# A change to a kernel

A Trainium2 kernel in raw Bass. Each change is traced through the code before it is run; then its result is given, and at the end why.

## The inputs

From the reference program:

~~~python
kernel_name = 'mk_conv_attn_hybrid_d2_conv_nchw768_r2_216f9c'
~~~

The reference program's inputs, by name, type and shape:

~~~text
x: float32 [8, 384, 32, 32]
L0_conv_proj_w: float32 [384, 384, 3, 3]
L0_conv_proj_b: float32 [384]
L0_conv_off_w: float32 [18, 384, 3, 3]
L0_conv_off_b: float32 [18]
L0_conv_mask_w: float32 [9, 384, 3, 3]
L0_conv_mask_b: float32 [9]
L0_conv_gamma: float32 [384]
L0_conv_beta: float32 [384]
L1_attn_w_qkv: float32 [384, 1152]
L1_attn_w_ln: float32 [384]
L1_attn_w_proj: float32 [384, 384]
L1_ffn_Wq: float32 [384, 384]
L1_ffn_bq: float32 [384]
L1_ffn_Wk: float32 [384, 384]
L1_ffn_bk: float32 [384]
L1_ffn_Wv: float32 [384, 384]
L1_ffn_bv: float32 [384]
L1_ffn_Wr: float32 [384, 12]
L1_ffn_br: float32 [12]
L1_ffn_Wo: float32 [384, 384]
L1_ffn_bo: float32 [384]
L1_ffn_ln_g: float32 [384]
L1_ffn_ln_b: float32 [384]
~~~

## The kernel

This version passes the check below. Parts that the changes do not touch are left out, as marked.

~~~python
from contextlib import ExitStack
import numpy as np
import concourse.bass as bass
from concourse import mybir
from concourse.alu_op_type import AluOpType as ALU
ACT = mybir.ActivationFunctionType
AX = mybir.AxisListType
F32 = mybir.dt.float32
BF16 = mybir.dt.bfloat16
U32 = mybir.dt.uint32
P = 128
BATCH, C, SIDE = 8, 384, 32
PIX = SIDE * SIDE
CH = C // P
TAPS = 9
TILES = PIX // P
BLOCKS = BATCH * TILES
GROUP = 4
# ... lines 19 to 24 left out
LEAD = SIDE + 1
IMG_ROWS = PIX + LEAD
HEADS, HD = 12, 32
KEPT = 6
# ... lines 29 to 50 left out
    before = np.arange(HEADS)[None, :] < np.arange(HEADS)[:, None]
# ... lines 52 to 54 left out
        "before": np.tile(before.astype(f), (P, 1, 1)),
# ... lines 56 to 63 left out
class Chain:
    def __init__(self, eng, sem, base):
        self.eng, self.sem, self.base, self.n = eng, sem, base, 0
    def step(self, ins, apart=False):
        self.n += 1
        ins.then_inc(self.sem, 1)
        self.eng.wait_ge(self.sem, self.base + self.n)
        if apart:
            self.eng.nop(nofuse=True)
def build(nc, io):
# ... lines 74 to 77 left out
    with ExitStack() as whole:
        def sem(name):
            return whole.enter_context(nc.semaphore(name))
        def sb(stack, name, shape, dt=F32):
            return stack.enter_context(nc.sbuf_tensor(name, [P] + shape, dt))
        def bank(stack, name, dt=F32, width=512):
            return stack.enter_context(nc.psum_tensor(name, [P, width], dt))
        ident = sb(whole, "ident", [P])
        neg_half = sb(whole, "neg_half", [BLOCKS])
        token_stats = sb(whole, "token_stats", [BLOCKS, 2])
        token_rstd = sb(whole, "token_rstd", [BLOCKS])
# ... lines 89 to 99 left out
def offsets_and_table(nc, io, sem, sb, bank, x_img, table, ident, tap_index, corner_w, neg_half, y):
    NOUT = 3 * TAPS
    with ExitStack() as mem:
# ... lines 103 to 107 left out
        tok = [sb(mem, f"a_tok{u}", [TILES, C]) for u in range(2)]
# ... lines 109 to 118 left out
        rstd = sb(mem, "a_rstd", [CH])
        shift = sb(mem, "a_shift", [CH])
# ... lines 121 to 124 left out
        base = sb(mem, "a_base", [TILES, 2 * TAPS])
# ... lines 126 to 156 left out
        with nc.Block() as block:
            @block.sync
            def _(sp):
# ... lines 160 to 171 left out
                for s, d in enumerate(CORNER_SHIFT):
                    for first, many in ((0, LEAD - d), (LEAD - d + PIX, d)):
                        if many:
                            sp.dma_start(img_rows[first:first + many, :, s * C:(s + 1) * C],
                                         tok[0][0:many]).then_inc(gaps_filled, 16)
                def turn(j, u, more):
# ... lines 178 to 180 left out
                    for s, d in enumerate(CORNER_SHIFT):
                        first = (2 * j + u) * IMG_ROWS + LEAD - d
                        dst = table[bass.ds(first, PIX), s * C:(s + 1) * C].rearrange("(t p) c -> p t c", p=P)
                        sp.dma_start(dst, tok[u][:]).then_inc(table_written[u], 16)
# ... lines 185 to 192 left out
            def _(pool):
                nc.gpsimd.memset(tok[0][:], 0.0).then_inc(cleared, 1)
                nc.gpsimd.memset(neg_half[:], -0.5).then_inc(cleared, 1)
# ... lines 196 to 199 left out
                with pool.Fori(0, BATCH) as n:
                    pool.wait_ge(var_ready, n + 1)
                    nc.gpsimd.tensor_tensor(rstd[:], gvar[:], neg_half[:, 0:CH], ALU.pow).then_inc(rstd_ready, 1)
            @block.vector
            def _(dve):
# ... lines 205 to 211 left out
                def front(j, u):
# ... lines 213 to 224 left out
                    nc.vector.tensor_tensor(stat[:, :, 1], stat[:, :, 1], mv[:, :, 1], ALU.add).then_inc(stats_ready, 1)
# ... lines 226 to 229 left out
                    nc.vector.tensor_scalar(gvar[:], gvar[:], 1e-5, None, ALU.add).then_inc(var_ready, 1)
# ... lines 231 to 233 left out
                    nc.vector.scalar_tensor_tensor(norm_shift[u][:], gstat[:, :, 0], -1.0, rstd[:], ALU.mult,
                                                   ALU.mult).then_inc(norm_ready, 1)
                    assert c.n == 7
                def back(j, u):
# ... lines 238 to 240 left out
                    for i in range(TILES):
                        dve.wait_ge(tp_ready, TILES * n + i + 1)
                        nc.vector.tensor_copy(tok[u][:, i], tps[i % 2][:, 0:C]).then_inc(tp_free, 1)
# ... lines 244 to 272 left out
                    for g in range(2):
                        for a in range(2):
                            for b in range(2):
                                rows = slice(g * GROUP, (g + 1) * GROUP)
# ... lines 277 to 291 left out
            def _(act):
                act.wait_ge(cleared, 5)
                def front(j, u):
# ... lines 295 to 297 left out
                    for o in range(CH):
                        img = x_in[u][:, o].rearrange("p (h w) -> p h w", w=SIDE)
                        for dx in range(3):
                            to, fro, width = max(0, 1 - dx), max(0, dx - 1), SIDE - abs(dx - 1)
                            last = nc.scalar.activation(
                                xpad[u][:, dx, o, 1:1 + SIDE, to:to + width], img[:, :, fro:fro + width], ACT.Identity,
                                bias=norm_shift[u][:, o:o + 1], scale=norm_scale[u][:, o:o + 1])
# ... lines 305 to 359 left out
def deform_conv(nc, io, sem, sb, bank, table, ident, tap_index, corner_w, y, conv_stats):
    STEPS = 2 * TAPS
    TURN = STEPS * GROUP
    SLOTS = 4
    with ExitStack() as mem:
# ... lines 365 to 386 left out
        with nc.Block() as block:
# ... lines 388 to 406 left out
            def _(dve):
# ... lines 408 to 427 left out
                with dve.Fori(0, BATCH) as n:
                    for t in range(TURN):
                        s, i = divmod(t, GROUP)
                        g, k = divmod(s, TAPS)
                        if t % (TURN // 2) == 0:
                            dve.wait_ge(mixed, TURN * n + t + 1)
                            nc.vector.tensor_copy(index[1 - g][:], tap_index[:, bass.ds(2 * n + g + 1, 1)]).then_inc(
                                index_ready, 1)
                            nc.vector.tensor_copy(weight[:], corner_w[:, bass.ds(2 * n + g, 1)]).then_inc(gchain, 1)
# ... lines 437 to 451 left out
            def _(act):
                with act.Fori(0, BATCH) as n:
                    for t in range(TURN):
                        s, i = divmod(t, GROUP)
                        if i == 0:
                            act.wait_ge(sampled_free, STEPS * n + s + 1)
# ... lines 458 to 465 left out
            def _(pe):
                pe.wait_ge(consts, 32)
                def product(n, s):
# ... lines 469 to 471 left out
                    pe.wait_ge(evacuated, GROUP * (STEPS * n + s + 1))
# ... lines 473 to 496 left out
def batch_norm_gelu(nc, io, sem, sb, bank, x_img, ident, neg_half, y, conv_stats, token_stats, token_rstd):
    WIDE = GROUP * P
    with ExitStack() as mem:
# ... lines 500 to 505 left out
        rstd = sb(mem, "c_rstd", [CH])
        scale = sb(mem, "c_scale", [CH])
        shift = sb(mem, "c_shift", [CH])
        tst = sb(mem, "c_tst", [GROUP, 6])
        tmv = sb(mem, "c_tmv", [GROUP, 2])
# ... lines 511 to 526 left out
        with nc.Block() as block:
# ... lines 528 to 536 left out
            def _(pool):
                pool.wait_ge(var_ready, 1)
                nc.gpsimd.tensor_tensor(rstd[:], var[:], neg_half[:, 0:CH], ALU.pow).then_inc(rstd_ready, 1)
                with pool.Fori(0, BATCH) as n:
                    for u in range(2):
                        pool.wait_ge(act_ready, 2 * n + u + 1)
                        pool.wait_ge(x_loaded[u], 16 * (n + 1))
                        nc.gpsimd.tensor_tensor(x_in[u][:], x_in[u][:], act_out[u][:], ALU.add).then_inc(summed, 1)
                pool.wait_ge(token_var, 1)
                nc.gpsimd.tensor_tensor(token_rstd[:], tvar[:], neg_half[:], ALU.pow).then_inc(token_done, 1)
            @block.vector
            def _(dve):
# ... lines 549 to 556 left out
                nc.vector.tensor_scalar(var[:], mv[:, :, 1], 1e-5, None, ALU.add).then_inc(var_ready, 1)
# ... lines 558 to 560 left out
                nc.vector.tensor_tensor(shift[:], beta[:], shift[:], ALU.subtract).then_inc(coef_ready, 1)
                with dve.Fori(0, BATCH) as n:
                    for u in range(2):
                        for i in range(GROUP):
                            count = TILES * n + u * GROUP + i
                            blk = bass.ds(count, 1)
                            c = Chain(dve, lchain, 3 * count)
                            dve.wait_ge(transposed, count + 1)
# ... lines 569 to 575 left out
                nc.vector.tensor_scalar(tvar[:], token_stats[:, :, 1], 1e-5, None, ALU.add).then_inc(token_var, 1)
            @block.scalar
            def _(act):
                act.wait_ge(coef_ready, 1)
                with act.Fori(0, BATCH) as n:
                    for u in range(2):
                        act.wait_ge(summed, 2 * n + u + 1)
                        act.nop(nofuse=True)
                        for o in range(CH):
                            last = nc.scalar.activation(
                                act_out[u][:, o].rearrange("p (b q) -> p b q", q=P),
                                y[:, bass.ds(TILES * n + u * GROUP, GROUP), o], ACT.Gelu,
                                bias=shift[:, o:o + 1], scale=scale[:, o:o + 1])
                        last.then_inc(act_ready, 1)
            @block.tensor
            def _(pe):
                with pe.Fori(0, BATCH) as n:
                    for u in range(2):
                        pe.wait_ge(summed, 2 * n + u + 3)
                        for i in range(GROUP):
                            count = TILES * n + u * GROUP + i
                            pe.wait_ge(tps_free, count + 1)
# ... lines 598 to 601 left out
def block_attention(nc, io, sem, sb, bank, ident, neg_half, y, tokens, token_stats, token_rstd):
    SCALE = 1.0 / float(np.sqrt(np.float32(HD)))
    with ExitStack() as mem:
# ... lines 605 to 633 left out
        tmv = sb(mem, "d_tmv", [1, 2])
# ... lines 635 to 639 left out
        h_ready = sem("d_h_ready")
# ... lines 641 to 668 left out
        with nc.Block() as block:
            @block.sync
            def _(sp):
# ... lines 672 to 677 left out
                with sp.Fori(0, BLOCKS) as n:
                    sp.wait_ge(out_done, n + 2)
                    sp.dma_start(tokens[n], y[:, bass.ds(n, 1)].rearrange("p n o q -> p (n o q)")).then_inc(stored, 16)
                sp.wait_ge(stored, 16 * BLOCKS)
            @block.gpsimd
            def _(pool):
                pool.wait_ge(consts, 16 * CONSTS)
                nc.gpsimd.tensor_tensor(rot_a[:], rot_a[:], w_ln[:, 0], ALU.mult).then_inc(tables, 1)
                nc.gpsimd.tensor_tensor(rot_b[:], rot_b[:], w_ln[:, 1], ALU.mult).then_inc(tables, 1)
# ... lines 687 to 689 left out
                with pool.Fori(0, BLOCKS) as n:
                    pool.wait_ge(ms_ready, n + 1)
                    nc.gpsimd.tensor_tensor(rqk[:], ms[:], neg_half[:, 0:2], ALU.pow).then_inc(rqk_ready, 1)
                    for w in range(2):
                        pool.wait_ge(parts, 2 * n + w + 1)
                        nc.gpsimd.tensor_tensor(qk[:, w], part_a[:, w], part_b[:, w], ALU.add).then_inc(rotated, 1)
                pool.wait_ge(token_var, 1)
                nc.gpsimd.tensor_tensor(token_rstd[:], tvar[:], neg_half[:], ALU.pow).then_inc(token_done, 1)
            @block.vector
            def _(dve):
# ... lines 700 to 704 left out
                def front_norm(n):
                    blk = bass.ds(n, 1)
                    dve.wait_ge(qkt_ready, n + 1)
                    nc.vector.tensor_scalar(h[:], y[:, blk].rearrange("p n o q -> p (n o q)"),
                                            token_stats[:, blk, 0], token_rstd[:, blk], ALU.subtract,
                                            ALU.mult).then_inc(h_ready, 1)
                def front_rotate(n):
                    dve.wait_ge(squared, n + 1)
                    nc.vector.tensor_scalar(ms[:], ssq[:], 1.0 / C, 1e-6, ALU.mult, ALU.add).then_inc(ms_ready, 1)
# ... lines 714 to 725 left out
                def back_top(n):
# ... lines 727 to 732 left out
                    nc.vector.tensor_scalar(neg_top[:], top[:], -SCALE, None, ALU.mult).then_inc(top_ready, 1)
                def back_rest(n):
                    blk = bass.ds(n, 1)
# ... lines 736 to 740 left out
                    nc.vector.reciprocal(inv[:], psum[:]).then_inc(bchain, 1)
# ... lines 742 to 744 left out
                    nc.vector.tensor_tensor(mixed[:].rearrange(hd, d=HD), b_s[3][:, 0:C].rearrange(hd, d=HD),
                                            inv[:].unsqueeze(2).to_broadcast([P, HEADS, HD]),
                                            ALU.mult).then_inc(mixed_ready, 1)
                    dve.wait_ge(out_psum, n + 1)
                    tok = y[:, blk].rearrange("p n o q -> p (n o q)")
                    nc.vector.tensor_tensor(tok, tok, b_s[1][:, 0:C], ALU.add).then_inc(bchain, 1)
# ... lines 751 to 765 left out
                nc.vector.tensor_scalar(tvar[:], token_stats[:, :, 1], 1e-5, None, ALU.add).then_inc(token_var, 1)
            @block.scalar
            def _(act):
# ... lines 769 to 784 left out
                def back_exp(n):
                    act.wait_ge(top_ready, n + 1)
                    for head in range(HEADS):
                        c, r = divmod(head, 4)
                        last = nc.scalar.activation(prob[:, head], b_s[r][:, c * P:(c + 1) * P], ACT.Exp,
                                                    bias=neg_top[:, head:head + 1], scale=SCALE,
# ... lines 791 to 815 left out
            def _(pe):
# ... lines 817 to 821 left out
                def front_h(n):
                    pe.wait_ge(h_ready, n + 1)
# ... lines 824 to 838 left out
                def back_scores(n, u):
                    pe.wait_ge(qkt_ready, n + 2)
                    pe.wait_ge(out_done, n + 1)
                    for c in range(CH):
                        for r in range(4):
                            rows = slice(HD * r, HD * (r + 1))
# ... lines 845 to 889 left out
def head_attention(nc, io, sem, sb, bank, out_img, tokens, ident, neg_half, token_stats, token_rstd):
# ... lines 891 to 893 left out
    SCALE = 1.0 / float(np.sqrt(np.float32(HD)))
    HALF = PIX // 2
    STEPS = TILES
    LAST = BATCH - 1
    STACKS = 3
    UNITS = 2 * STEPS
    F32R = mybir.dt.float32r
    NEXT_TILES = [[0], [1, 2], [3], [4], [5], [6], [7], []]
    ROW_STEP = [4, 7]
    PREP = [("w", 0), ("w", 1), ("w", 2), ("bias", 0), ("w", 3), ("wbv", 4), ("v", 0), ("v", 1),
# ... lines 904 to 922 stand in the diff
    class Fills:
        def __init__(self, n, tail, prep):
            if n is None:
                self.base = 0
            elif tail:
                self.base = 2 * PREPS + BOTH * (n - 1)
                if isinstance(n, int) and n == BATCH:
                    self.base += TAILS - BOTH
            else:
                self.base = PREPS
            self.order = ordered(tail, prep)
        def of(self, fill):
            return self.base + self.order.index(fill) + 1
    with ExitStack() as mem:
# ... lines 937 to 942 left out
        rows = sb(mem, "e_rows", [3, C])
        slot_of = sb(mem, "e_slot_of", [WIDE])
        head_of = sb(mem, "e_head_of", [CH, HEADS])
        before = sb(mem, "e_before", [HEADS, HEADS])
# ... lines 947 to 952 stand in the diff
        mean_b = sb(mem, "e_mean_b", [CH, P])
        logit = sb(mem, "e_logit", [HEADS])
        beats = sb(mem, "e_beats", [HEADS, HEADS])
        ties = sb(mem, "e_ties", [HEADS, HEADS])
# ... lines 957 to 963 left out
        bias = [sb(mem, f"e_bias{u}", [KEPT]) for u in range(2)]
        bv_kept = sb(mem, "e_bv_kept", [WIDE])
        v = [sb(mem, f"e_v{u}", [TILES, KEPT, 2 * HD]) for u in range(2)]
        high = sb(mem, "e_high", [HALF], F32R)
        low = sb(mem, "e_low", [HALF], F32R)
        stack = [sb(mem, f"e_stack{i}", [2, PIX], F32R) for i in range(STACKS)]
        part_top = sb(mem, "e_part_top", [TILES, 2])
        top = sb(mem, "e_top", [TILES])
        prob = [sb(mem, f"e_prob{i}", [HALF]) for i in range(4)]
        den = sb(mem, "e_den", [HALF])
        ctx = [sb(mem, f"e_ctx{u}", [SIDES, PIX]) for u in range(2)]
# ... lines 975 to 980 stand in the diff
        tmv = [sb(mem, f"e_tmv{i}", [2]) for i in range(2)]
        zvar = [sb(mem, f"e_zvar{i}", [1]) for i in range(2)]
        zrstd = [sb(mem, f"e_zrstd{i}", [1]) for i in range(2)]
        fin = [sb(mem, f"e_fin{i}", [CH, P]) for i in range(2)]
        b_next = [bank(mem, f"e_next{f}") for f in range(2)]
        b_s = [bank(mem, f"e_s{f}") for f in range(2)]
        b_acc = [bank(mem, f"e_acc{i}") for i in range(2)]
        b_x = bank(mem, "e_x")
        b_z = bank(mem, "e_z")
# ... lines 990 to 996 stand in the diff
        mean_ready = sem("e_mean_ready")
        select_ready = sem("e_select_ready")
        qk_psum = sem("e_qk_psum")
        high_ready = sem("e_high_ready")
        split_done = sem("e_split_done")
        stacked = [sem(f"e_stacked{i}") for i in range(STACKS)]
# ... lines 1003 to 1008 left out
        prob_ready = sem("e_prob_ready")
        prob_used = sem("e_prob_used")
        den_ready = sem("e_den_ready")
# ... lines 1012 to 1026 stand in the diff
        STACK_DMA = 16 * 12
        img_tokens = tokens.rearrange("(b t) p c -> b p t c", t=TILES)
        def head(n, s):
            return KEPT * n + s
        def stacked_count(n, s):
            return STACK_DMA * (2 * n + s // STACKS + 1)
        def turns(eng, turn):
            turn(0, 0, tail=False)
# ... lines 1035 to 1037 left out
            turn(LAST, 1, prep=False)
        with nc.Block() as block:
            @block.sync
            def _(sp):
                def load_image(n):
                    sp.dma_start(tok[:], img_tokens[n]).then_inc(tok_loaded, 16)
                def stack_up(n, s):
                    g, k = head(n, s), s % STACKS
                    sp.wait_ge(split_done, g + 1)
                    sp.nop(nofuse=True)
                    if not isinstance(g, int) or g >= STACKS:
                        sp.wait_ge(s_psum, UNITS * (g - STACKS + 1))
                        sp.nop(nofuse=True)
                    for w, order in enumerate(((high, high, low), (high, low, high))):
                        for at, src in enumerate(order):
                            for f in range(2):
                                part = slice(HD * (2 * w + f), HD * (2 * w + f + 1))
                                sp.dma_start(
                                    stack[k][HD * at:HD * (at + 1), w, f * HALF:(f + 1) * HALF].bitcast(F32),
                                    src[part].bitcast(F32)).then_inc(stacked[k], 16)
                def load_tile(n, k):
                    sp.wait_ge(z_ready, TILES * n + k + 1)
                    sp.nop(nofuse=True)
                    sp.dma_start(t_tok[k % 2][:], img_tokens[n, :, k]).then_inc(t_tok_loaded[k % 2], 16)
                def store(n, k):
                    sp.wait_ge(fin_ready, TILES * n + k + 1)
                    sp.nop(nofuse=True)
# ... lines 1065 to 1081 stand in the diff
                            load_image(n + 2)
                for dst, name in ((w_t, "w_t"), (w_o, "w_o"), (w_r, "w_r"), (b_r, "b_r"), (b_qk, "b_qk"), (b_v, "b_v"),
                                  (rows, "rows"), (slot_of, "slot_of"), (head_of, "head_of"), (before, "before")):
                    sp.dma_start(dst[:], io[name]).then_inc(consts, 16)
                load_image(0)
                sp.wait_ge(h_ready, TILES)
                load_image(1)
                stack_up(0, 0)
                stack_up(0, 1)
                turn(0, tail=False)
                with sp.Fori(1, LAST - 1) as n:
# ... lines 1093 to 1170 stand in the diff
                dve.sem_inc(part_ready, 2)
                dve.sem_inc(prob_ready, 2)
                dve.sem_inc(prob_used, 4)
                dve.sem_inc(acc_free, 2)
                dve.sem_inc(z_ready, 2)
# ... lines 1176 to 1186 stand in the diff
                    c.step(nc.vector.tensor_tensor(logit[:], b_z[:, 0:HEADS], b_r[:], ALU.add))
                    dve.sem_inc(z_free, 1)
                    square = [P, HEADS, HEADS]
                    mine = logit[:].unsqueeze(2).to_broadcast(square)
# ... lines 1191 to 1193 left out
                    c.step(nc.vector.tensor_tensor(ties[:], ties[:], before[:], ALU.mult))
                    c.step(nc.vector.tensor_tensor(beats[:], beats[:], ties[:], ALU.add))
                    c.step(nc.vector.reduce_sum(rank[:], beats[:], AX.X))
                    c.step(nc.vector.tensor_scalar(keep[:], rank[:], KEPT - 0.5, None, ALU.is_lt))
                    c.step(nc.vector.tensor_tensor(keep[:], keep[:], logit[:], ALU.add))
# ... lines 1199 to 1211 left out
                def mean(n, u, count):
                    dve.wait_ge(z_free, count.of(("h", TILES - 1)) + 1)
                    nc.vector.reduce_sum(mean_h[:], h_t[u][:], AX.X).then_inc(rchain, 1)
                    dve.wait_ge(rchain, n + 1)
                    nc.vector.tensor_scalar(mean_b[:], mean_h[:].unsqueeze(2).to_broadcast([P, CH, P]), 1.0 / PIX, None,
                                            ALU.mult).then_inc(mean_ready, 1)
                def take(n, u, fill, count):
                    kind, k = fill
                    if kind == "bias":
                        dve.wait_ge(z_full, count.of(fill))
                        for w in range(2):
                            part = slice(2 * HD * w, 2 * HD * (w + 1))
# ... lines 1224 to 1226 left out
                    elif kind == "v":
                        dve.wait_ge(z_full, count.of(fill))
                        nc.vector.tensor_tensor(
                            v[u][:, 2 * k:2 * k + 2, :, 0:HD],
                            b_z[:, 0:2 * WIDE].rearrange("p (t s d) -> p t s d", t=2, d=HD),
                            bv_kept[:].rearrange("p (s d) -> p s d", d=HD).unsqueeze(1).to_broadcast([P, 2, KEPT, HD]),
                            ALU.add).then_inc(z_free, 1)
                    elif kind == "logit":
                        router(n, count)
                    elif kind == "out":
                        i = k % 2
                        dve.wait_ge(hb_ready, TILES * n + k + 1)
                        dve.wait_ge(z_full, count.of(fill))
                        c = Chain(dve, tchain, 3 * (TILES * n + k))
                        c.step(nc.vector.tensor_tensor(z[i][:], b_z[:, 0:C], hb[i][:], ALU.add))
                        dve.sem_inc(z_free, 1)
# ... lines 1243 to 1248 stand in the diff
                    nc.vector.scalar_tensor_tensor(low[:], b_x[:], bias[u][:, s:s + 1], high[:], ALU.add,
                                                   ALU.subtract).then_inc(split_done, 1)
                def maxima(n, s, t):
                    g = head(n, s)
                    if t % 4 == 0:
                        half = t // 4
                        if s or not isinstance(n, int) or n:
# ... lines 1256 to 1260 left out
                def join(n, s, half):
                    g = head(n, s)
                    dve.wait_ge(part_ready, UNITS * g + 8 * (half + 1) + 2)
                    part = slice(4 * half, 4 * half + 4)
# ... lines 1265 to 1275 stand in the diff
                        part = slice(2 * HD * f, 2 * HD * f + HD)
                        last = nc.vector.tensor_tensor(ctx[u][to, s // 3, f * HALF:(f + 1) * HALF],
                                                       b_acc[s % 2][part], den[part], ALU.mult)
                    last.then_inc(acc_free, 1)
                def turn(n, u, tail=True, prep=True):
                    count = Fills(n, tail, prep)
                    for s in range(KEPT):
                        for c in range(STEPS):
                            if s + 1 < KEPT or prep:
                                at = (n, s + 1) if s + 1 < KEPT else (n + 1, 0)
                                for t in NEXT_TILES[c]:
                                    maxima(*at, t)
                                if c in ROW_STEP:
                                    join(*at, ROW_STEP.index(c))
                            if c == 0 and s + 2 < KEPT:
# ... lines 1291 to 1300 stand in the diff
                            if prep and s == 1 and c == 0:
                                mean(n + 1, 1 - u, count)
                first = Fills(None, False, True)
                for f in first.order:
                    if f[0] == "logit":
                        mean(0, 0, first)
                    take(0, 0, f, first)
# ... lines 1308 to 1311 left out
                        join(0, 0, t // 4)
                split(0, 1, 0)
                turns(dve, turn)
                divide(LAST, KEPT - 1, 1)
# ... lines 1316 to 1321 stand in the diff
                    kind, k = fill
                    if kind in ("h", "w", "wbv", "wo", "turned"):
                        act.wait_ge(z_full, count.of(fill))
                    if kind == "h":
                        nc.scalar.activation(h_t[u][:, :, k * P:(k + 1) * P],
                                             b_z[:, 0:C].rearrange("p (o q) -> p o q", q=P), ACT.Copy).then_inc(z_free, 1)
                    elif kind == "w":
# ... lines 1329 to 1331 left out
                    elif kind == "wbv":
                        nc.scalar.activation(w_kept[u][:, 2 * k], b_z[:, 0:WIDE], ACT.Copy)
                        nc.scalar.activation(bv_kept[:], b_z[:, WIDE:2 * WIDE], ACT.Copy).then_inc(z_free, 1)
                    elif kind == "wo":
                        nc.scalar.activation(wo_kept[u][0:LOT, k], b_z[0:LOT, 0:C], ACT.Copy).then_inc(z_free, 1)
                    elif kind == "turned":
                        act.wait_ge(written[k % 2], 16 * (TILES // 2 * n + k // 2 + 1))
                        nc.scalar.activation(fin[k % 2][:], b_z[:, 0:C].rearrange("p (o q) -> p o q", q=P),
# ... lines 1340 to 1345 stand in the diff
                    if s:
                        act.wait_ge(stacked[(s - 1) % STACKS], stacked_count(n, s - 1))
                    elif not isinstance(n, int) or n:
                        act.wait_ge(stacked[(KEPT - 1) % STACKS], stacked_count(n - 1, KEPT - 1))
                    nc.scalar.activation(high[:], b_x[:], ACT.Identity, bias=bias[u][:, s:s + 1]).then_inc(high_ready, 1)
                def row(n, s, half):
                    g = head(n, s)
                    act.wait_ge(row_psum, 2 * g + half + 1)
                    nc.scalar.activation(stack[s % STACKS][96:97, 0, half * HALF:(half + 1) * HALF], b_x[96:97],
                                         ACT.Copy).then_inc(row_ready, 1)
                def exponentials(n, s, c):
                    for f in range(2):
# ... lines 1358 to 1360 left out
                        nc.scalar.activation(prob[(2 * c + f) % 4][:], b_s[f][:], ACT.Exp, scale=SCALE).then_inc(
                            prob_ready, 1)
                def denominators(n, s):
# ... lines 1364 to 1366 left out
                    for f in range(2):
                        last = nc.scalar.activation(den[2 * HD * f:2 * HD * f + HD],
                                                    b_acc[s % 2][2 * HD * f + HD:2 * HD * (f + 1)], ACT.Copy)
                    last.then_inc(den_ready, 1)
                def turn(n, u, tail=True, prep=True):
                    count = Fills(n, tail, prep)
                    for s in range(KEPT):
                        for c in range(STEPS):
                            if c == 0 and s + 2 < KEPT:
                                project(n, s + 2, u)
                            elif c == 0 and prep:
                                project(n + 1, s + 2 - KEPT, 1 - u)
                            if c == 1 and s:
# ... lines 1380 to 1396 stand in the diff
                    row(0, 0, half)
                project(0, 1, 0)
# ... lines 1399 to 1410 stand in the diff
                    if kind == "h":
                        pe.wait_ge(h_ready, TILES * n + k + 1)
                        for o in range(CH):
                            last = nc.tensor.transpose(b_z[:, o * P:(o + 1) * P], h[k % 2][:, o * P:(o + 1) * P], ident[:])
                    elif kind == "logit":
# ... lines 1416 to 1419 left out
                    elif kind in ("w", "wbv"):
# ... lines 1421 to 1449 left out
                    elif kind == "out":
                        if k == 0:
                            pe.wait_ge(acc_free, KEPT * (n + 1) + 2)
# ... lines 1453 to 1455 left out
                    elif kind == "turned":
                        pe.wait_ge(z_ready, TILES * n + k + 3)
                        for o in range(CH):
                            last = nc.tensor.transpose(b_z[:, o * P:(o + 1) * P], z[k % 2][:, o * P:(o + 1) * P], ident[:])
                    last.then_inc(z_full, 1)
# ... lines 1461 to 1473 left out
                def next_scores(n, s, t):
# ... lines 1475 to 1477 left out
                    for f in range(2):
                        i = UNITS * g + 2 * t + f
                        pe.wait_ge(part_ready, i + 1)
                        nc.tensor.matmul(b_next[f][:], stack[k][0:96, 0, t * P:(t + 1) * P],
                                         stack[k][0:96, 1, f * HALF:(f + 1) * HALF], start=True, stop=True).then_inc(
                            next_psum, 1)
                def rows_of(n, s, half, first=False):
                    g = head(n, s)
                    pe.wait_ge(top_ready, 2 * g + half + 1)
                    pe.wait_ge(split_done, g + 1 if first else g + 2)
# ... lines 1488 to 1494 left out
                def scores(n, s, c):
                    k = s % STACKS
                    for f in range(2):
                        i = UNITS * head(n, s) + 2 * c + f
                        pe.wait_ge(prob_ready, i + 1)
                        nc.tensor.matmul(b_s[f][:], stack[k][0:97, 1, c * P:(c + 1) * P],
                                         stack[k][0:97, 0, f * HALF:(f + 1) * HALF], start=True, stop=True).then_inc(
# ... lines 1502 to 1512 left out
                def turn(n, u, tail=True, prep=True):
                    count = Fills(n, tail, prep)
                    for s in range(KEPT):
                        following = (n, s + 1) if s + 1 < KEPT else (n + 1, 0)
                        for c in range(STEPS):
# ... lines 1518 to 1530 left out
                            elif c == 0:
                                pe.wait_ge(row_ready, 2 * (head(n, s) + 1))
# ... lines 1533 to 1538 left out
                first = Fills(None, False, True)
# ... lines 1540 to 1552 left out
def kernel(**inputs):
# ... lines 1554 to 1585 left out
    arrays["rows"] = _np.tile(_np.stack([a["L1_ffn_bo"], a["L1_ffn_ln_g"], a["L1_ffn_ln_b"]]), (P, 1, 1))
# ... lines 1587 to 1597 left out
~~~

## The check

Each version is built for the chip and then run in the instruction-level simulator with its race detector on. The run must end, and the outputs must be finite and agree with the reference within bounds. A version can fail by a data race, a semaphore race, a deadlock, NaN or inf, wrong values, a read of memory that it has not written, or a refusal by the build. The simulator fills memory that was never written with NaN and refuses most reads of bytes that still belong to an earlier tile. The race detector takes semaphore waits and drains, with what follows from them, as order. Queue order serves between TensorE's matmuls and transposes, except in the row-tile case below; on another engine it does not order a compute instruction's write after an earlier compute instruction's read, whatever the distance. It also counts as data races, when nothing orders them, two engines on one PSUM bank and 32-partition quadrant, reads included; two matmuls from different row tiles of one tiling mode into one bank and quadrant; and two Pool instructions in which different Q7 cores both read or both write the same 16 partitions, the cores being counted from each operand's start partition. A wait on an engine's compute instruction covers its earlier compute instructions. Most reads of SBUF or PSUM bytes last written under another tensor's name are refused, padding included.

## Change 1, to the kernel above

~~~diff
--- before.py
+++ after.py
@@ -904,19 +904,22 @@
             ("v", 2), ("v", 3), ("wo", 0), ("wo", 1)]
     def fills(s, c, tail, prep):
         out = []
-        if tail and c in (0, 4):
-            k = 2 * (s - 1) + c // 4 - 1
+        if tail and c in (0, 4) and 1 <= s <= 4:
+            out.append(("out", 2 * (s - 1) + c // 4))
+        if tail and c in (3, 7):
+            k = 2 * (s - 1) + (c + 1) // 4 - 2
             if 0 <= k < TILES:
                 out.append(("turned", k))
-        if tail and c in (1, 5) and 1 <= s <= 4:
-            out.append(("out", 2 * (s - 1) + c // 4))
         if prep and s == 0:
             out.append(("h", c))
-        if prep and s == 1 and c == 3:
+        if prep and s == 1 and c == 5:
             out.append(("logit", 0))
-        if prep and 2 <= s <= 4 and c % 4 >= 2:
-            out.append(PREP[4 * (s - 2) + 2 * (c // 4) + c % 4 - 2])
+        if prep and 2 <= s <= 4 and c % 4 in (1, 2):
+            out.append(PREP[4 * (s - 2) + 2 * (c // 4) + c % 4 - 1])
         return out
+    def residual_of(s, c):
+        k = 2 * s if c == 7 else 2 * s - 1
+        return k if c in (3, 7) and 0 <= k < TILES else None
     def ordered(tail, prep):
         return [f for s in range(KEPT) for c in range(STEPS) for f in fills(s, c, tail, prep)]
     PREPS, BOTH, TAILS = (len(ordered(*kind)) for kind in ((False, True), (True, True), (True, False)))
@@ -947,6 +950,8 @@
         tok = sb(mem, "e_tok", [TILES, C])
         img_mean = sb(mem, "e_img_mean", [TILES])
         img_rstd = sb(mem, "e_img_rstd", [TILES])
+        img_shift = sb(mem, "e_img_shift", [TILES])
+        minus_one = sb(mem, "e_minus_one", [HALF])
         h = [sb(mem, f"e_h{t}", [C]) for t in range(2)]
         h_t = [sb(mem, f"e_h_t{u}", [CH, PIX]) for u in range(2)]
         mean_h = sb(mem, "e_mean_h", [CH])
@@ -975,6 +980,7 @@
         t_tok = [sb(mem, f"e_t_tok{i}", [C]) for i in range(2)]
         t_mean = sb(mem, "e_t_mean", [TILES])
         t_rstd = sb(mem, "e_t_rstd", [TILES])
+        t_shift = sb(mem, "e_t_shift", [TILES])
         hb = [sb(mem, f"e_hb{i}", [C]) for i in range(2)]
         z = [sb(mem, f"e_z{i}", [C]) for i in range(2)]
         tst = sb(mem, "e_tst", [6])
@@ -990,7 +996,7 @@
         consts = sem("e_consts")
         ones_set = sem("e_ones_set")
         tok_loaded = sem("e_tok_loaded")
-        stats_copied = sem("e_stats_copied")
+        img_stats = sem("e_img_stats")
         h_ready = sem("e_h_ready")
         z_full = sem("e_z_full")
         z_free = sem("e_z_free")
@@ -1012,15 +1018,17 @@
         inverted = sem("e_inverted")
         acc_free = sem("e_acc_free")
         t_tok_loaded = [sem(f"e_t_tok_loaded{i}") for i in range(2)]
-        t_stats_copied = sem("e_t_stats_copied")
+        t_stats = sem("e_t_stats")
+        residual_made = sem("e_residual_made")
         hb_ready = sem("e_hb_ready")
         zvar_ready = sem("e_zvar_ready")
+        zrstd_ready = sem("e_zrstd_ready")
+        znorm_ready = sem("e_znorm_ready")
         z_ready = sem("e_z_ready")
         fin_ready = sem("e_fin_ready")
         written = [sem(f"e_written{i}") for i in range(2)]
         pchain = sem("e_pchain")
         tchain = sem("e_tchain")
-        hchain = sem("e_hchain")
         zchain = sem("e_zchain")
         rchain = sem("e_rchain")
         CONSTS = 10
@@ -1065,17 +1073,19 @@
                     sp.dma_start(out_img[n, :, :, k * P:(k + 1) * P], fin[k % 2][:]).then_inc(written[k % 2], 16)
                 def turn(n, tail=True, prep=True, load=True):
                     for s in range(KEPT):
-                        if s + 2 < KEPT or prep:
-                            stack_up(n if s + 2 < KEPT else n + 1, (s + 2) % KEPT)
                         if tail and s == 0:
                             load_tile(n - 1, 0)
                             load_tile(n - 1, 1)
-                        if tail and s:
-                            for k in (2 * s - 3, 2 * s - 2):
-                                if 0 <= k < TILES - 2:
-                                    load_tile(n - 1, k + 2)
-                                if 0 <= k < TILES:
-                                    store(n - 1, k)
+                        if tail and 2 <= s <= 4:
+                            load_tile(n - 1, 2 * s - 1)
+                        if s + 2 < KEPT or prep:
+                            stack_up(n if s + 2 < KEPT else n + 1, (s + 2) % KEPT)
+                        if tail and s >= 2:
+                            store(n - 1, 2 * s - 3)
+                        if tail and 1 <= s <= 3:
+                            load_tile(n - 1, 2 * s)
+                        if tail and 1 <= s <= 4:
+                            store(n - 1, 2 * s - 2)
                         if load and s == 1:
                             sp.wait_ge(h_ready, TILES * (n + 2))
                             sp.nop(nofuse=True)
@@ -1093,78 +1103,82 @@
                     turn(n)
                 turn(LAST - 1, load=False)
                 turn(LAST, prep=False, load=False)
+                load_tile(LAST, 0)
+                load_tile(LAST, 1)
                 for k in range(TILES):
-                    load_tile(LAST, k)
-                    if k:
-                        store(LAST, k - 1)
-                store(LAST, TILES - 1)
+                    if k + 2 < TILES:
+                        load_tile(LAST, k + 2)
+                    store(LAST, k)
                 for i in range(2):
                     sp.wait_ge(written[i], 16 * (BLOCKS // 2 + 1))
             @block.gpsimd
             def _(pool):
                 for u in range(2):
                     nc.gpsimd.memset(v[u][:], 1.0).then_inc(ones_set, 1)
-                def normalise(n, u, t, z_of):
-                    if t == 0:
-                        pool.wait_ge(tok_loaded, 16 * (n + 1))
-                        pool.nop(nofuse=True)
-                        blk = bass.ds(TILES * n, TILES)
-                        if not isinstance(n, int) or n:
-                            pool.wait_ge(h_ready, TILES * n)
-                            pool.nop(nofuse=True)
-                        nc.gpsimd.tensor_copy(img_mean[:], token_stats[:, blk, 0]).then_inc(stats_copied, 1)
-                        nc.gpsimd.tensor_copy(img_rstd[:], token_rstd[:, blk]).then_inc(stats_copied, 1)
-                        pool.wait_ge(stats_copied, 2 * n + 2)
-                    if z_of is not None:
-                        pool.wait_ge(z_full, z_of)
+                def statistics(n, counter, mean, rstd, shift):
+                    blk = bass.ds(TILES * n, TILES)
+                    c = Chain(pool, counter, 4 * n)
                     pool.nop(nofuse=True)
-                    nc.gpsimd.tensor_scalar(h[t % 2][:], tok[:, t], img_mean[:, t:t + 1], img_rstd[:, t:t + 1],
-                                            ALU.subtract, ALU.mult).then_inc(h_ready, 1)
-                def residual(n, k):
-                    if k == 0:
-                        blk = bass.ds(TILES * n, TILES)
-                        pool.wait_ge(z_ready, TILES * n + 2)
-                        pool.nop(nofuse=True)
-                        nc.gpsimd.tensor_copy(t_mean[:], token_stats[:, blk, 0]).then_inc(t_stats_copied, 1)
-                        nc.gpsimd.tensor_copy(t_rstd[:], token_rstd[:, blk]).then_inc(t_stats_copied, 1)
-                        pool.wait_ge(t_stats_copied, 2 * n + 2)
-                    i = k % 2
-                    pool.wait_ge(t_tok_loaded[i], 16 * (TILES // 2 * n + k // 2 + 1))
-                    pool.nop(nofuse=True)
-                    nc.gpsimd.tensor_scalar(hb[i][:], t_tok[i][:], t_mean[:, k:k + 1], t_rstd[:, k:k + 1],
-                                            ALU.subtract, ALU.mult).then_inc(hchain, 1)
-                    pool.wait_ge(hchain, TILES * n + k + 1)
-                    nc.gpsimd.tensor_tensor(hb[i][:], hb[i][:], rows[:, 0], ALU.add).then_inc(hb_ready, 1)
+                    c.step(nc.gpsimd.tensor_copy(mean[:], token_stats[:, blk, 0]), apart=True)
+                    c.step(nc.gpsimd.tensor_copy(rstd[:], token_rstd[:, blk]))
+                    c.step(nc.gpsimd.tensor_tensor(shift[:], mean[:], rstd[:], ALU.mult))
+                    nc.gpsimd.tensor_tensor(shift[:], shift[:], minus_one[:, 0:TILES], ALU.mult).then_inc(counter, 1)
+                def image_statistics(n):
+                    if not isinstance(n, int) or n:
+                        pool.wait_ge(h_ready, TILES * n)
+                    statistics(n, img_stats, img_mean, img_rstd, img_shift)
+                def tail_statistics(n):
+                    if not isinstance(n, int) or n:
+                        pool.wait_ge(residual_made, TILES * n)
+                    statistics(n, t_stats, t_mean, t_rstd, t_shift)
+                def add_bias(n, k):
+                    pool.wait_ge(residual_made, TILES * n + k + 1)
+                    nc.gpsimd.tensor_tensor(hb[k % 2][:], hb[k % 2][:], rows[:, 0], ALU.add).then_inc(hb_ready, 1)
+                def root(n, k):
+                    pool.wait_ge(zvar_ready, TILES * n + k + 1)
+                    nc.gpsimd.tensor_tensor(zrstd[k % 2][:], zvar[k % 2][:], neg_half[:, 0:1], ALU.pow).then_inc(
+                        zrstd_ready, 1)
                 def finish(n, k):
                     i = k % 2
-                    c = Chain(pool, zchain, 4 * (TILES * n + k))
-                    pool.wait_ge(zvar_ready, TILES * n + k + 1)
-                    c.step(nc.gpsimd.tensor_tensor(zrstd[i][:], zvar[i][:], neg_half[:, 0:1], ALU.pow), apart=True)
-                    c.step(nc.gpsimd.tensor_scalar(z[i][:], z[i][:], tmv[i][:, 0:1], zrstd[i][:], ALU.subtract, ALU.mult))
+                    c = Chain(pool, zchain, 2 * (TILES * n + k))
+                    pool.wait_ge(znorm_ready, TILES * n + k + 1)
                     c.step(nc.gpsimd.tensor_tensor(z[i][:], z[i][:], rows[:, 1], ALU.mult))
                     c.step(nc.gpsimd.tensor_tensor(z[i][:], z[i][:], rows[:, 2], ALU.add))
                     nc.gpsimd.tensor_tensor(z[i][:], z[i][:], t_tok[i][:], ALU.add).then_inc(z_ready, 1)
+                def invert(n, s):
+                    pool.wait_ge(den_ready, head(n, s) + 1)
+                    nc.gpsimd.tensor_tensor(den[0:96], den[0:96], minus_one[0:96], ALU.pow).then_inc(inverted, 1)
                 def turn(n, u, tail=True, prep=True):
-                    count = Fills(n, tail, prep)
                     if prep:
-                        for t in range(TILES):
-                            normalise(n + 1, 1 - u, t, count.of(("h", t - 2)) if t >= 2 else count.base)
+                        image_statistics(n + 1)
                     if tail:
-                        residual(n - 1, 0)
-                        for k in range(TILES):
-                            if k + 1 < TILES:
-                                residual(n - 1, k + 1)
-                            finish(n - 1, k)
+                        tail_statistics(n - 1)
+                    for s in range(KEPT):
+                        for c in range(STEPS):
+                            if c == 1 and s:
+                                invert(n, s - 1)
+                            elif c == 1 and tail:
+                                invert(n - 1, KEPT - 1)
+                            if tail and 1 <= s <= 4 and c in (0, 4):
+                                root(n - 1, 2 * (s - 1) + c // 4)
+                            if tail and 1 <= s <= 4 and c in (1, 5):
+                                finish(n - 1, 2 * (s - 1) + c // 4)
+                            if tail and residual_of(s, c) is not None:
+                                add_bias(n - 1, residual_of(s, c))
+                nc.gpsimd.memset(minus_one[:], -1.0).then_inc(ones_set, 1)
+                nc.gpsimd.memset(den[:], 1.0).then_inc(ones_set, 1)
+                pool.wait_ge(ones_set, 4)
                 pool.wait_ge(consts, 16 * CONSTS)
-                first = Fills(None, False, True)
-                for t in range(TILES):
-                    normalise(0, 0, t, first.of(("h", t - 2)) if t >= 2 else None)
+                image_statistics(0)
                 turns(pool, turn)
-                residual(LAST, 0)
+                invert(LAST, KEPT - 1)
+                tail_statistics(LAST)
+                add_bias(LAST, 0)
                 for k in range(TILES):
+                    root(LAST, k)
+                    finish(LAST, k)
                     if k + 1 < TILES:
-                        residual(LAST, k + 1)
-                    finish(LAST, k)
+                        add_bias(LAST, k + 1)
             @block.vector
             def _(dve):
                 dve.sem_inc(z_free, 1)
@@ -1176,11 +1190,11 @@
                 for i in range(2):
                     dve.sem_inc(written[i], 16)
                 dve.wait_ge(consts, 16 * CONSTS)
-                dve.wait_ge(ones_set, 2)
+                dve.wait_ge(ones_set, 4)
                 for i in range(STACKS):
                     nc.vector.tensor_scalar(stack[i][96:97, 1], v[0][96:97].rearrange("p t k d -> p (t k d)")[:, 0:PIX],
                                             -1.0, None, ALU.mult).then_inc(ones_set, 1)
-                dve.wait_ge(ones_set, 2 + STACKS)
+                dve.wait_ge(ones_set, 4 + STACKS)
                 def router(n, count):
                     c = Chain(dve, pchain, 11 * n)
                     dve.wait_ge(z_full, count.of(("logit", 0)))
@@ -1243,6 +1257,11 @@
                         c.step(nc.vector.bn_stats(tst[:], z[i][:]), apart=True)
                         c.step(nc.vector.bn_aggr(tmv[i][:], tst[:]))
                         nc.vector.tensor_scalar(zvar[i][:], tmv[i][:, 1:2], 1e-12, None, ALU.add).then_inc(zvar_ready, 1)
+                def norm(n, k):
+                    i = k % 2
+                    dve.wait_ge(zrstd_ready, TILES * n + k + 1)
+                    nc.vector.tensor_scalar(z[i][:], z[i][:], tmv[i][:, 0:1], zrstd[i][:], ALU.subtract,
+                                            ALU.mult).then_inc(znorm_ready, 1)
                 def split(n, s, u):
                     g = head(n, s)
                     dve.wait_ge(high_ready, g + 1)
@@ -1265,11 +1284,6 @@
                     nc.vector.reduce_max(top[:, part], part_top[:, part], AX.X).then_inc(top_ready, 1)
                 def divide(n, s, u):
                     g = head(n, s)
-                    dve.wait_ge(den_ready, g + 1)
-                    for f in range(2):
-                        part = slice(2 * HD * f, 2 * HD * f + HD)
-                        last = nc.vector.reciprocal(den[part], den[part])
-                    last.then_inc(inverted, 1)
                     dve.wait_ge(inverted, g + 1)
                     to = slice(HD * (s % 3), HD * (s % 3 + 1))
                     for f in range(2):
@@ -1291,10 +1305,12 @@
                                 split(n, s + 2, u)
                             elif c == 0 and prep:
                                 split(n + 1, s + 2 - KEPT, 1 - u)
-                            if c == 1 and s:
+                            if c == 2 and s:
                                 divide(n, s - 1, u)
-                            elif c == 1 and tail:
+                            elif c == 2 and tail:
                                 divide(n - 1, KEPT - 1, 1 - u)
+                            if tail and 1 <= s <= 4 and c in (1, 5):
+                                norm(n - 1, 2 * (s - 1) + c // 4)
                             for f in fills(s, c, tail, prep):
                                 of_before = f[0] in ("out", "turned")
                                 take(n - 1 if of_before else n + 1, 1 - u, f, count)
@@ -1316,6 +1332,8 @@
                 last = Fills(BATCH, True, False)
                 for f in last.order:
                     take(LAST, 1, f, last)
+                    if f[0] == "out":
+                        norm(LAST, f[1])
             @block.scalar
             def _(act):
                 def take(n, u, fill, count):
@@ -1340,6 +1358,21 @@
                                              ACT.Copy).then_inc(fin_ready, 1)
                         act.wait_ge(fin_ready, TILES * n + k + 1)
                         act.sem_inc(z_free, 1)
+                def normalise(n, t, z_of):
+                    if t == 0:
+                        act.wait_ge(tok_loaded, 16 * (n + 1))
+                        act.wait_ge(img_stats, 4 * (n + 1))
+                    if z_of is not None:
+                        act.wait_ge(z_full, z_of)
+                    nc.scalar.activation(h[t % 2][:], tok[:, t], ACT.Identity, bias=img_shift[:, t:t + 1],
+                                         scale=img_rstd[:, t:t + 1]).then_inc(h_ready, 1)
+                def residual(n, k):
+                    i = k % 2
+                    act.wait_ge(t_stats, 4 * (n + 1))
+                    act.wait_ge(t_tok_loaded[i], 16 * (TILES // 2 * n + k // 2 + 1))
+                    act.wait_ge(z_ready, TILES * n + k + 1)
+                    nc.scalar.activation(hb[i][:], t_tok[i][:], ACT.Identity, bias=t_shift[:, k:k + 1],
+                                         scale=t_rstd[:, k:k + 1]).then_inc(residual_made, 1)
                 def project(n, s, u):
                     g = head(n, s)
                     act.wait_ge(qk_psum, g + 1)
@@ -1380,17 +1413,25 @@
                                 denominators(n, s - 1)
                             elif c == 1 and tail:
                                 denominators(n - 1, KEPT - 1)
+                            if prep and s == 0:
+                                normalise(n + 1, c, count.of(("h", c - 2)) if c >= 2 else count.base)
                             exponentials(n, s, c)
                             for f in fills(s, c, tail, prep):
                                 of_before = f[0] in ("out", "turned")
                                 take(n - 1 if of_before else n + 1, 1 - u, f, count)
+                            if tail and residual_of(s, c) is not None:
+                                residual(n - 1, residual_of(s, c))
                             if c in ROW_STEP and s + 1 < KEPT:
                                 row(n, s + 1, ROW_STEP.index(c))
                             elif c in ROW_STEP and prep:
                                 row(n + 1, 0, ROW_STEP.index(c))
                 act.wait_ge(consts, 16 * CONSTS)
                 first = Fills(None, False, True)
+                normalise(0, 0, None)
                 for f in first.order:
+                    if f[0] == "h" and f[1] + 1 < TILES:
+                        t = f[1] + 1
+                        normalise(0, t, first.of(("h", t - 2)) if t >= 2 else None)
                     take(0, 0, f, first)
                 project(0, 0, 0)
                 for half in range(2):
@@ -1399,12 +1440,15 @@
                 turns(act, turn)
                 denominators(LAST, KEPT - 1)
                 last = Fills(BATCH, True, False)
+                residual(LAST, 0)
                 for f in last.order:
                     take(LAST, 1, f, last)
+                    if f[0] == "out" and f[1] + 1 < TILES:
+                        residual(LAST, f[1] + 1)
             @block.tensor
             def _(pe):
                 pe.wait_ge(consts, 16 * CONSTS)
-                pe.wait_ge(ones_set, 2 + STACKS)
+                pe.wait_ge(ones_set, 4 + STACKS)
                 def fill(n, u, what, count):
                     kind, k = what
                     pe.wait_ge(z_free, count.of(what))
~~~

### Trace

1. The diff in order.
 - `fills` moves out to c 0/4, turned to c 3/7, logit to (1,5) and PREP to c%4 in (1,2); all share bank `b_z`, `z_full` and `z_free`. `residual_of` is new.
 - New tiles: `img_shift`, `t_shift`, `minus_one`.
 - Semaphores: `img_stats`, `t_stats`, `residual_made`, `zrstd_ready`, `znorm_ready`; `hchain` goes.
 - SP reorders `load_tile`, `stack_up` and `store`.
 - Pool loses `normalise` and `residual`. It gains statistics, `add_bias`, `root`, `invert` and two memsets, and `ones_set` thresholds rise by 2.
 - DVE gains `norm`, loses two reciprocals, and divides at c 2.
 - ACT gains `normalise` and `residual`. The PE threshold follows.

2. Fill positions. Out k is at (1,0),(1,4),(2,0)...(4,4) for k 0..7. Turned k is at (1,7),(2,3),(2,7),(3,3),(3,7),(4,3),(4,7),(5,3), also eight. PREP index 4(s-2)+2(c//4)+c%4-1 runs 0..11 over twelve entries. So PREPS=8+1+12=21, TAILS=16, BOTH=37, and the bases in `Fills` still hold. No cell has two fills.

3. Does out k+2 overwrite `z[i]` before turned k has read it? Out 2 at (2,0) follows turned 0 at (1,7); out 3 at (2,4) follows turned 1 at (2,3). DVE waits `z_full, count.of(fill)`, a later count than the turned one, and the Trainium skill states that matmuls complete in program order. Closed. The same reasoning covers `wo_kept`: wo 0 at (4,5) follows out 7 at (4,4), and ACT waits `z_full` before its write.

4. Does `mean` hang after out 0? It waits `z_free` at base+8+1. The initial 1 plus eight h takes gives base+9, and out 0 was filled only after that. Its logit consumer is at (1,5), with `mean` at (1,0).

5. Statistics. Chain base 4n, three steps and a final increment give 4(n+1), which ACT awaits. The nop from `apart=True` stands before the second dynamic copy. `shift` becomes -mean*rstd, each step waited. For reuse, `h_ready >= 8n` means every `normalise` of the previous image has read `img_rstd` and `img_shift`; `residual_made >= 8n` does the same for the tail pair. Image 1 in turn 0 waits h_ready 8, met by the prologue. `Identity(x*rstd + shift)` is the same quantity up to rounding.

6. `h[t % 2]` on ACT: t>=2 waits z_full of h t-2, t<2 waits the base, so PE has read the buffer. Can ACT at (0,c) block PE? For c>=2 `normalise` needs only the PE fill of cell c-2, whose own inputs are earlier ACT work. In the prologue `normalise(0,0)`, then t=1 before take h0, then t=2 after h0's count: no cycle. `tok` is reloaded after h_ready 8(n+2), now counted by ACT, the reader.

7. Residual chain, k=0: `residual(0)` at (0,7), `add_bias(0)` at (0,7), out 0 at (1,0), `root(0)` Pool (1,0), `norm(0)` DVE (1,1), `finish(0)` Pool (1,1), turned 0 (1,7). k=2: `residual(2)` at (1,7) waits z_ready 8n+3, that is 2 initial plus `finish(0)`. Out 2 at (2,0) follows. k=7: `residual(7)` (4,3), out 7 (4,4), `finish(7)` (4,5), turned 7 (5,3). Each producer precedes its consumer.

8. Can DVE overwrite `tmv[i]` while its earlier `norm` still reads? Queue order would not serve. Out k+2 waits `hb_ready`, which follows `residual_made` k+2, `z_ready` from `finish(k)`, and `znorm_ready` from `norm(k)`. The read is covered. `zvar`, `zrstd` and `hb` lie on the same chain. `zchain` base 2(...) matches two steps; `tchain` keeps three.

9. SP. s=1: `stack_up(n,3)`, load 2 (finish 0), store 0 (turned 0 at (1,7)). s=2: load 3 (finish 1 at (1,5)), `stack_up(n,4)`, store 1 at (2,3), load 4 (finish 2 at (2,1)), store 2. `residual(3)` at (2,3) has load 3; `residual(4)` at (2,7) has load 4, since store 1 needs only (2,3). s=4: load 7 waits finish 5 at (3,5), before `residual(7)`. s=5: store 7. Next turn, loads 0 and 1 wait finishes 6 and 7. Does a load before `stack_up` starve the next head? Its waits are all from the previous head's cells. No cycle. Turned k needs store k-2: issued before it in every trip.

10. Epilogue. ACT: residual 0, then residual k+1 after each out k. `residual(3)` after out 2 needs load 3, which follows store 0, which follows turned 0; turned 0 precedes out 2 in `last.order`. DVE alternates out k with `norm(k)`; Pool does root, finish, `add_bias(k+1)`. Residual 7 follows out 6 and finish 5. It drains.

11. `invert` reads `den[0:96]`, including 32:64, which ACT never writes. Unwritten bytes? `memset(den[:], 1.0)` fills them, waited by `ones_set, 4`, and 1 to the power -1 stays 1. ACT's first `den` write follows `img_stats`, issued after that wait. Operands are SBUF fp32 starting at partition 0, legal on Pool, and the same cores serve the same partitions. Pool re-reads rows 32:64 one head later: it waits `den_ready`, and ACT's write must follow the previous divide's reads, hence `inverted`. That ACT wait is in lines left out, but the `den` reuse it protects already existed.

12. Divide at (s,2) waits `inverted`, from Pool (s,1), from ACT's denominators (s,1). For s 1 to 4 in a turn with a tail, Pool's prior item is `root` at (s,0), fed by DVE's out at (s,0). `acc_free` is needed only by later heads, and by out 0 at (1,0) for divide 5 at (0,2). `ones_set`: Pool gives 4, DVE adds 3 only after waiting 4, PE waits 7; nothing can be met early.

13. Growth is 2048+64 bytes; the total cannot be formed. Weighing: no place gives a certain failure. The riskiest new access is DVE's in-place `norm` on `z[i]` with `tmv[i]`, closed by `zrstd_ready` before it and the `hb_ready` chain after it. What remains is doubt over left-out waits on `den` and PE's cell order. The forecast is a pass.

Verdict before the run: it passes the check (chance of passing: 84 in 100).

### Result

The version passed the check.

## Why change 1 passed

A near version deadlocked:

~~~text
DeadlockException: Deadlock detected!
simulate(): machine quiescent with 25 timeline(s) still parked — deadlock:
  core 0 I-10473: parked on SemWait { wait: SyncWait { sync_type: semaphore, id: 213, ant_name: Some("e_hb_ready"), wait_mode: sem_ge_imm, wait_value: Some(59), wait_reg: None }, receive_overhead_ns: 11 }
  core 0 I-13143: parked on SemWait { wait: SyncWait { sync_type: semaphore, id: 209, ant_name: Some("e_t_tok_loaded0"), wait_mode: sem_ge_imm, wait_value: Some(480), wait_reg: None }, receive_overhead_ns: 4 }
[cut]
~~~

From that version to this one:

~~~diff
--- before.py
+++ after.py
@@ -1104,9 +1104,10 @@
                 turn(LAST - 1, load=False)
                 turn(LAST, prep=False, load=False)
+                load_tile(LAST, 0)
+                load_tile(LAST, 1)
                 for k in range(TILES):
-                    load_tile(LAST, k)
-                    if k:
-                        store(LAST, k - 1)
-                store(LAST, TILES - 1)
+                    if k + 2 < TILES:
+                        load_tile(LAST, k + 2)
+                    store(LAST, k)
                 for i in range(2):
                     sp.wait_ge(written[i], 16 * (BLOCKS // 2 + 1))
~~~

The tightest point is the drain after the last turn. `last.order` runs out 0, out 1, turned 0, out 2. ACT calls `residual(LAST, f[1] + 1)` after each out, so `residual(LAST, 2)` stands before turned 0. It needs tile 2 in `t_tok[0]`.

Here SP issues `load_tile(LAST, 0)`, `load_tile(LAST, 1)`, then `load_tile(LAST, k + 2)` before `store(LAST, k)`. Load 2 waits only for `z_ready` 8·7+3 = 59, which the two initial increments plus `finish` through tile 0 of the last image meet. Load 3 follows store 0, and `residual(LAST, 3)` follows turned 0, so later trips drain as well.

The near version had load 0, load 1, store 0, load 2. Store 0 waits `fin_ready` from turned 0, which is queued on ACT behind `residual(LAST, 2)`, which waits for load 2: a cycle. The message fits. `e_t_tok_loaded0` at 480 is 16·(4·7+1+1), so k = 2, and `e_hb_ready` at 59 is 8·7+2+1, DVE's out 2. The semaphores and values are in the message; the engines behind the instruction ids are read from the code. The rule comes from the code: each queue runs in order, so a load must not stand behind a store whose producer needs it.

The trace in hindsight. The forecast was right. Step 10 treats the drain, but tests `residual(3)` and 7. The tight case is `residual(LAST, 2)`, issued before turned 0, which holds only because load 2 precedes store 0. Step 13 names the in-place `norm` as riskiest; the near run points to the drain order.

Step 9 is false in "Its waits are all from the previous head's cells": at s = 0, loads 0 and 1 wait for finishes 6 and 7, at (4,1) and (4,5) of the previous turn, two heads back. The conclusion stands.

Step 11 rests in part on a left-out ACT wait before `den` is rewritten, and step 13 also leaves PE's cell order open. The pass settles both for the simulator; the chip is not run.

To carry over. When a double-buffered load and store sequence is reordered and its consumer moves to another engine, walk the drain after the last turn separately, checking for each tile whether its load stands behind a store whose producer is queued after the load's consumer.
